# A change to a kernel

A Trainium2 kernel in raw Bass. Each change is traced through the code before it is run; then its result is given, and at the end why.

## The inputs

The reference program's inputs, by name, type and shape:

~~~text
x: float32 [8192, 128]
adj: float32 [8192, 8192]
L0_gnn_h: float32 [8192, 128]
L1_gnn_W_msg: float32 [128, 128]
L1_gnn_b_msg: float32 [128]
L1_gnn_W_ih: float32 [384, 128]
L1_gnn_W_hh: float32 [384, 128]
L1_gnn_b_ih: float32 [384]
L1_gnn_b_hh: float32 [384]
~~~

## The kernel

This version passes the check below. Lines that stand in the diff are not repeated here, as marked.

~~~python
from contextlib import ExitStack
import concourse.bass as bass
from concourse import mybir
FP32 = mybir.dt.float32
FP32R = mybir.dt.float32r
ALU = mybir.AluOpType
ACT = mybir.ActivationFunctionType
P = 128
N = 8192
CH = 512
JT = 4
NC = N // CH
GW = JT * CH
RAW = 4
SPL = 2
HT = JT // 2
HALF = HT * CH
NH = 2 * SPL
HW = JT * P
NA = NC * NC
NB = NC * (NC + 1) // 2
ALPHA = 0.1
EPS = 1e-5
MSG, I_R, I_Z, I_N, H_R, H_Z, H_N = range(7)
def gnn_program(nc, adj, x_rows, x_cols, h_cols, weights, biases, identity, out):
    x2_spill = nc.dram_tensor("x2_spill", (NC, P, CH), FP32).ap()
    part_spill = nc.dram_tensor("part_spill", (NC, P, CH), FP32).ap()
    ctx = ExitStack()
    with ctx:
        at = [-(-nc.sbuf_base // 64) * 64]
        def place(name, shape, dtype=FP32, offset=None):
            size = 4
            for n in shape[1:]:
                size *= n
            if offset is None:
                offset, at[0] = at[0], at[0] + -(-size // 64) * 64
            return nc.alloc_sbuf_tensor_at(name, shape, dtype, offset=offset)
        h1_at = at[0]
        h1_hi = place("h1_hi", [P, NC, HW], FP32R)
        h1_lo = place("h1_lo", [P, NC, HW], FP32R)
        h2_hi = place("h2_hi", [P, NC, HW], FP32R)
        h2_lo_at = at[0]
        h2_lo = place("h2_lo", [P, NC, HW], FP32R)
# ... lines 44 to 50 stand in the diff
        parts = place("parts", [P, 2, JT, 6])
        moments = place("moments", [P, 2, JT, 2])
        var_eps = place("var_eps", [P, 2, JT])
        rstd = place("rstd", [P, 2, JT])
        power = place("power", [P, JT])
        epsilon = place("epsilon", [P, JT])
        tenth = place("tenth", [P, 1])
        carrier = place("carrier", [P, 1])
        act_carrier = place("act_carrier", [P, 1])
        xc_in = place("xc_in", [P, CH])
        hc_in = place("hc_in", [P, CH])
        x_mix = place("x_mix", [P, CH])
        x2 = place("x2", [P, CH])
        normed = place("normed", [P, HW])
        part_out = place("part_out", [P, CH])
        assert at[0] <= nc.sbuf_usable_end
        at[0] = h1_at
        w_raw = place("w_raw", [P, 7, P])
        w_hi = place("w_hi", [P, 7, P], FP32R)
        w_lo = place("w_lo", [P, 7, P], FP32R)
        part_in = place("part_in", [P, CH])
        agg = place("agg", [P, CH])
        agg_hi = place("agg_hi", [P, CH], FP32R)
        agg_lo = place("agg_lo", [P, CH], FP32R)
        msg = place("msg", [P, CH])
        msg_hi = place("msg_hi", [P, CH], FP32R)
        msg_lo = place("msg_lo", [P, CH], FP32R)
        h2_sum = place("h2_sum", [P, HW])
        state = place("state", [P, CH])
        state_hi = place("state_hi", [P, CH], FP32R)
        state_lo = place("state_lo", [P, CH], FP32R)
        reset = place("reset", [P, CH])
        update = place("update", [P, CH])
        new = place("new", [P, CH])
        pre_a = place("pre_a", [P, CH])
        pre_b = place("pre_b", [P, CH])
        diff = place("diff", [P, CH])
        mixed = place("mixed", [P, CH])
        gru = place("gru", [P, CH])
        x2_in = place("x2_in", [P, CH])
        result = place("result", [P, CH])
        assert at[0] <= h1_at + 2 * 4 * NC * HW
        def bank(name, shape):
            return ctx.enter_context(nc.psum_tensor(name, shape, FP32))
        acc = bank("acc", [P, 2 * CH])
        acc2 = bank("acc2", [P, CH])
        turned = bank("turned", [P, CH])
        g_r = bank("g_r", [P, CH])
        g_z = bank("g_z", [P, CH])
        g_in = bank("g_in", [P, CH])
        g_hn = bank("g_hn", [P, CH])
        def sem(name):
            return ctx.enter_context(nc.semaphore(name))
        x_landed = [sem(f"x_landed{i}") for i in range(4)]
        raw_landed = [sem(f"raw_landed{i}") for i in range(RAW)]
        const_landed = sem("const_landed")
        cols_landed = sem("cols_landed")
        cols_used = sem("cols_used")
        power_set = sem("power_set")
        hi_ready = sem("hi_ready")
        lo_ready = sem("lo_ready")
        adj_used = sem("adj_used")
        parts_ready = sem("parts_ready")
# ... lines 114 to 119 stand in the diff
        mix_half = sem("mix_half")
        mix_ready = sem("mix_ready")
        x2_ready = sem("x2_ready")
        x2_stored = sem("x2_stored")
        x2_turned = sem("x2_turned")
        part_ready = sem("part_ready")
        part_stored = sem("part_stored")
        w_landed = sem("w_landed")
        w_hi_ready = sem("w_hi_ready")
        w_ready = sem("w_ready")
        bias_ready = sem("bias_ready")
        part_landed = sem("part_landed")
        sum_ready = sem("sum_ready")
        state_turned = sem("state_turned")
        state_out = sem("state_out")
        state_hi_ready = sem("state_hi_ready")
        state_ready = sem("state_ready")
        agg_out = sem("agg_out")
        agg_hi_ready = sem("agg_hi_ready")
        agg_ready = sem("agg_ready")
        msg_done = sem("msg_done")
        msg_out = sem("msg_out")
        msg_hi_ready = sem("msg_hi_ready")
        msg_ready = sem("msg_ready")
        gates_done = sem("gates_done")
        reset_ready = sem("reset_ready")
        update_ready = sem("update_ready")
        pre_a_ready = sem("pre_a_ready")
        pre_ready = sem("pre_ready")
        new_ready = sem("new_ready")
        diff_ready = sem("diff_ready")
        mixed_ready = sem("mixed_ready")
        gru_ready = sem("gru_ready")
        x2_landed = sem("x2_landed")
        result_ready = sem("result_ready")
        out_stored = sem("out_stored")
        def row(t, k):
# ... lines 157 to 170 stand in the diff
                    sp.wait_ge(mix_ready, c)
                sp.dma_start(xc_in[:, :], row(x_cols, c)).then_inc(cols_landed, 16)
                sp.dma_start(hc_in[:, :], row(h_cols, c)).then_inc(cols_landed, 16)
            def store_x2(k):
                sp.wait_ge(x2_ready, k + 1)
                sp.dma_start(row(x2_spill, k), x2[:, :]).then_inc(x2_stored, 16)
            def store_part(k):
                sp.wait_ge(part_ready, k)
                sp.dma_start(row(part_spill, k), part_out[:, :]).then_inc(part_stored, 16)
            for q in range(4):
# ... lines 181 to 214 stand in the diff
            pool.memset(epsilon[:, :], EPS).then_inc(power_set, 1)
            pool.memset(tenth[:, :], ALPHA).then_inc(power_set, 1)
            def inverse_deviation(n, b):
                pool.wait_ge(moments_ready, n + 1)
                pool.tensor_tensor(var_eps[:, b, :], moments[:, b, :, 1], epsilon[:, :], ALU.add).then_inc(eps_added, 1)
                pool.wait_ge(eps_added, n + 1)
                pool.tensor_tensor(rstd[:, b, :], var_eps[:, b, :], power[:, :], ALU.pow).then_inc(rstd_ready, 1)
            def mix(c):
                if not isinstance(c, int):
                    pool.wait_ge(x2_ready, c)
                pool.wait_ge(cols_landed, 32 * (c + 1))
                pool.tensor_tensor(x_mix[:, :], hc_in[:, :], tenth[:, 0:1].to_broadcast([P, CH]), ALU.mult)\
                    .then_inc(mix_half, 1)
                pool.wait_ge(mix_half, c + 1)
                pool.tensor_tensor(x_mix[:, :], x_mix[:, :], xc_in[:, :], ALU.add).then_inc(mix_ready, 1)
            pool.wait_ge(power_set, 3)
            for q in range(NC):
                inverse_deviation(q, q % 2)
            mix(0)
            with pool.Fori(1, NC) as c:
                inverse_deviation(NC + c - 1, 0)
                mix(c)
            inverse_deviation(2 * NC - 1, 0)
            pool.wait_ge(adj_used, 2 * NA)
            pool.memset(part_in[:, :], 0.0).then_inc(part_landed, 16)
# ... lines 240 to 262 stand in the diff
                    table[:, bass.ds(k, 1), :].rearrange("p o n -> p (o n)")
                act.activation(to, normed[:, :], ACT.Relu).then_inc(h_hi_ready, 1)
            def part_evac(k):
                act.wait_ge(adj_used, 2 * NC * (k + 1))
# ... lines 267 to 277 stand in the diff
                    if q == 0:
                        if isinstance(c, int):
                            if c >= 2:
                                part_evac(c - 1)
                        else:
                            part_evac(c - 1)
                    if q == (1 if isinstance(c, int) else 3):
                        h_hi(NC + c - 1, h2_hi, c - 1)
            chunk(1)
            chunk(2)
            with act.Fori(3, NC) as c:
                chunk(c)
            part_evac(NC - 1)
            h_hi(2 * NC - 1, h2_hi, NC - 1)
            act.wait_ge(x2_stored, 16 * NC)
            act.wait_ge(part_stored, 16 * (NC - 1))
# ... lines 294 to 305 stand in the diff
            def msg_part(k):
                act.wait_ge(msg_done, k + 1)
# ... lines 308 to 317 stand in the diff
                act.activation(act_carrier[:, :], tenth[:, :], ACT.Copy)
            def state_part(k):
# ... lines 320 to 376 stand in the diff
            def statistics(n, rows, b):
                for t in range(JT):
                    last = dve.bn_stats(parts[:, b, t, :], rows[:, t * P:(t + 1) * P])
                last.then_inc(parts_ready, 1)
                dve.wait_ge(parts_ready, n + 1)
                dve.memset(carrier[:, :], 0.0)
                for t in range(JT):
# ... lines 384 to 390 stand in the diff
                    last = dve.tensor_scalar(normed[:, t * P:(t + 1) * P], rows[:, t * P:(t + 1) * P],
                                             moments[:, b, t, 0:1], rstd[:, b, t:t + 1], ALU.subtract, ALU.mult)
                last.then_inc(normed_ready, 1)
            def h_lo(n, hi_table, lo_table, k):
                dve.wait_ge(h_hi_ready, n + 1)
                if isinstance(k, int):
                    hi, lo = hi_table[:, k, :], lo_table[:, k, :]
                else:
                    hi = hi_table[:, bass.ds(k, 1), :].rearrange("p o n -> p (o n)")
                    lo = lo_table[:, bass.ds(k, 1), :].rearrange("p o n -> p (o n)")
                dve.scalar_tensor_tensor(lo, normed[:, :], 0.0, hi.bitcast(FP32), ALU.max, ALU.subtract)\
                    .then_inc(h_ready, 1)
# ... lines 403 to 418 stand in the diff
                if not isinstance(k, int) or k:
                    dve.wait_ge(x2_stored, 16 * k)
                src = acc[:, CH * (k % 2):CH * (k % 2) + CH] if isinstance(k, int) else \
                    acc[:, bass.ds(CH * (k % 2), CH)]
                dve.scalar_tensor_tensor(x2[:, :], src, 1.0 - ALPHA, x_mix[:, :], ALU.mult, ALU.add)\
                    .then_inc(x2_ready, 1)
            def x2_statistics(k):
                dve.wait_ge(x2_turned, k + 1)
                statistics(NC + k, turned[:, :], 0)
            def chunk(c):
                early = isinstance(c, int)
                for q in range(NC):
                    lo_part(NC * c + q, q % RAW)
                    if q == 0:
                        x2_evac(c - 1)
                    if q == 1:
                        x2_statistics(c - 1)
                    if q == (1 if early else 2):
                        normalise(NC + c - 1, turned[:, :], 0)
                    if q == (1 if early else 3):
                        h_lo(NC + c - 1, h2_hi, h2_lo, c - 1)
            chunk(1)
            chunk(2)
            with dve.Fori(3, NC) as c:
                chunk(c)
            x2_evac(NC - 1)
            x2_statistics(NC - 1)
            normalise(2 * NC - 1, turned[:, :], 0)
            h_lo(2 * NC - 1, h2_hi, h2_lo, NC - 1)
            dve.wait_ge(const_landed, 32)
            dve.tensor_tensor(gate_bias[:, :], bias[:, I_R:I_Z + 1], bias[:, H_R:H_Z + 1], ALU.add)\
                .then_inc(bias_ready, 1)
            dve.wait_ge(w_hi_ready, 1)
            dve.tensor_tensor(w_lo[:, :, :], w_raw[:, :, :], w_hi[:, :, :].bitcast(FP32), ALU.subtract)\
                .then_inc(w_ready, 1)
            def agg_evac(k, blocks_done):
                dve.wait_ge(adj_used, 2 * blocks_done)
                if isinstance(k, int):
                    src = acc[:, CH * (k % 2):CH * (k % 2) + CH]
                else:
                    src = acc[:, bass.ds(CH * (k % 2), CH)]
                dve.wait_ge(part_landed, 16 * (k + 1))
                dve.tensor_tensor(agg[:, :], src, part_in[:, :], ALU.add).then_inc(agg_out, 1)
                dve.wait_ge(agg_hi_ready, k + 1)
                dve.tensor_tensor(agg_lo[:, :], agg[:, :], agg_hi[:, :].bitcast(FP32), ALU.subtract)\
                    .then_inc(agg_ready, 1)
            def msg_split(k):
# ... lines 466 to 521 stand in the diff
            def product(to, w_hi, w_lo, m_hi, m_lo, start):
                pe.matmul(to, w_hi, m_hi, start=start, stop=False, skip_group_check=True)
                pe.matmul(to, w_lo, m_hi, start=False, stop=False, skip_group_check=True)
                return pe.matmul(to, w_hi, m_lo, start=False, stop=False, skip_group_check=True)
            def aggregate(to, hi_table, lo_table, q, h, moving, start):
                for t in range(h * HT, (h + 1) * HT):
                    tile = slice(t * P, (t + 1) * P)
                    last = product(to, hi_table[:, q, tile], lo_table[:, q, tile], *moving(t), start and t == 0)
                return last
            def static_slot(slot):
                return lambda t: (adj_hi[:, slot, t * CH:(t + 1) * CH], adj_lo[:, slot, t * CH:(t + 1) * CH])
            def turn(src, ready, count, done):
                pe.wait_ge(ready, count)
                for t in range(JT):
# ... lines 536 to 545 stand in the diff
                def layer1(q, h):
                    return aggregate(acc[:, bass.ds(bank1, CH)], h1_hi, h1_lo, q, h, static_slot(q % SPL), q == 0)
# ... lines 548 to 554 stand in the diff
                    pe.wait_ge(part_ready, c - 1)
                pe.wait_ge(h_ready, NC + 1)
                for h in range(2):
# ... lines 558 to 564 stand in the diff
                            layer2(q, h)
                        layer1(q, h).then_inc(adj_used, 1)
            turn(x2, x2_ready, NC, x2_turned)
            def gates(k):
                pe.wait_ge(state_ready, k + 1)
                for to, w in ((g_r, H_R), (g_z, H_Z), (g_hn, H_N)):
                    product(to[:, :], w_hi[:, w, :], w_lo[:, w, :], state_hi[:, :], state_lo[:, :], True)
                pe.wait_ge(msg_ready, k + 1)
                for to, w in ((g_r, I_R), (g_z, I_Z), (g_in, I_N)):
                    last = product(to[:, :], w_hi[:, w, :], w_lo[:, w, :], msg_hi[:, :], msg_lo[:, :], w == I_N)
                last.then_inc(gates_done, 1)
            def message(k):
                pe.wait_ge(agg_ready, k + 1)
                product(acc2[:, :], w_hi[:, MSG, :], w_lo[:, MSG, :], agg_hi[:, :], agg_lo[:, :], True)\
                    .then_inc(msg_done, 1)
            def turn_state(k):
                turn(h2_sum, sum_ready, k + 1, state_turned)
            pe.wait_ge(part_ready, NC - 1)
            done_reg = pe.alloc_register("pe_done")
            last_reg = pe.alloc_register("pe_last")
            before_reg = pe.alloc_register("pe_before")
# ... lines 586 to 594 stand in the diff
                    pe.wait_ge(h_ready, NC + q + 1)
                    hi, lo = (a[:, :, :].rearrange("p s n -> p (s n)") for a in (adj_hi, adj_lo))
# ... lines 597 to 618 stand in the diff
            gates(NC - 1)
def kernel(x, adj, L0_gnn_h, L1_gnn_W_msg, L1_gnn_b_msg, L1_gnn_W_ih, L1_gnn_W_hh, L1_gnn_b_ih, L1_gnn_b_hh):
    import numpy as np
    import concourse.bacc as bacc
    from concourse.bass_utils import run_bass_kernel_spmd
    a = np.asarray
    blocks = a(adj).reshape(NC, CH, NC, JT, P).transpose(0, 2, 4, 3, 1)[:, ::-1].reshape(NA, P, GW)
    arrays = {
        "adj_in": blocks,
        "x_rows_in": a(x).reshape(NC, JT, P, P).transpose(0, 2, 1, 3).reshape(NC, P, HW),
        "x_cols_in": a(x).reshape(NC, CH, P).transpose(0, 2, 1),
        "h_cols_in": a(L0_gnn_h).reshape(NC, CH, P).transpose(0, 2, 1),
        "weights_in": np.concatenate([a(L1_gnn_W_msg), a(L1_gnn_W_ih), a(L1_gnn_W_hh)], 0).reshape(7, P, P).transpose(2, 0, 1),
        "biases_in": np.concatenate([a(L1_gnn_b_msg), a(L1_gnn_b_ih), a(L1_gnn_b_hh)], 0).reshape(7, P).transpose(1, 0),
        "identity_in": np.eye(P, dtype=np.float32),
    }
    arrays = {name: np.ascontiguousarray(v) for name, v in arrays.items()}
    nc = bacc.Bacc("TRN2", target_bir_lowering=False, num_devices=1)
    args = [nc.dram_tensor(name, v.shape, FP32, kind="ExternalInput").ap() for name, v in arrays.items()]
    out = nc.dram_tensor("out_cols", (NC, P, CH), FP32, kind="ExternalOutput").ap()
    gnn_program(nc, *args, out)
    r = run_bass_kernel_spmd(nc, [arrays], core_ids=[0])
    return np.ascontiguousarray(a(r.results[0]["out_cols"]).transpose(0, 2, 1).reshape(N, P))
~~~

## The check

Each version is built for the chip and then run in the instruction-level simulator with its race detector on. The run must end, and the outputs must be finite and agree with the reference within bounds. A version can fail by a data race, a semaphore race, a deadlock, NaN or inf, wrong values, a read of memory that it has not written, or a refusal by the build. The simulator fills memory that was never written with NaN and refuses most reads of bytes that still belong to an earlier tile. The race detector takes semaphore waits and drains, with what follows from them, as order. Queue order serves between TensorE's matmuls and transposes, except in the row-tile case below; on another engine it does not order a compute instruction's write after an earlier compute instruction's read, whatever the distance. It also counts as data races, when nothing orders them, two engines on one PSUM bank and 32-partition quadrant, reads included; two matmuls from different row tiles of one tiling mode into one bank and quadrant; and two Pool instructions in which different Q7 cores both read or both write the same 16 partitions, the cores being counted from each operand's start partition. A wait on an engine's compute instruction covers its earlier compute instructions. Most reads of SBUF or PSUM bytes last written under another tensor's name are refused, padding included.

## Change 1, to the kernel above

~~~diff
--- before.py
+++ after.py
@@ -44,7 +44,9 @@
         x_in = place("x_in", [P, NC, HW], offset=h2_lo_at)
         raw = place("raw", [P, RAW, GW])
         adj_hi = place("adj_hi", [P, SPL, GW], FP32R)
+        adj_lo_at = at[0]
         adj_lo = place("adj_lo", [P, SPL, GW], FP32R)
+        h1_now = place("h1_now", [P, 2, HW], offset=adj_lo_at + 4 * (SPL * GW - 2 * HW))
         ident = place("ident", [P, P])
         bias = place("bias", [P, 7])
         gate_bias = place("gate_bias", [P, 2])
@@ -114,6 +116,7 @@
         moments_ready = sem("moments_ready")
         eps_added = sem("eps_added")
         rstd_ready = sem("rstd_ready")
+        h1_now_ready = sem("h1_now_ready")
         normed_ready = sem("normed_ready")
         h_hi_ready = sem("h_hi_ready")
         h_ready = sem("h_ready")
@@ -157,14 +160,47 @@
             return t[k] if isinstance(k, int) else t[bass.ds(k, 1)].rearrange("o p n -> (o p) n")
         def group(table, k):
             return table[:, k, :] if isinstance(k, int) else table[:, bass.ds(k, 1), :].rearrange("p o n -> p (o n)")
+        def row_of(eng, turn):
+            r = (turn // 2 + (turn % 2) * (NC - 1 - 2 * (turn // 2))) % NC
+            return r if isinstance(turn, int) else eng.snap(r)
+        def rows_of_pass_b(eng, name, split, first, second, third):
+            last = eng.alloc_register(name + "_last")
+            before = eng.alloc_register(name + "_before")
+            first_at = eng.alloc_register(name + "_first_at")
+            second_at = eng.alloc_register(name + "_second_at")
+            third_at = eng.alloc_register(name + "_third_at")
+            for register, value in ((last, 0), (before, 0), (first_at, NC), (second_at, NB), (third_at, NB)):
+                eng.reg_mov(register, value)
+            with eng.Fori(0, NB // RAW) as m4:
+                for u in range(RAW):
+                    m = RAW * m4 + u
+                    split(m, u)
+                    with eng.If(m == eng.snap(second_at)):
+                        second(last, before)
+                    with eng.If(m == eng.snap(third_at)):
+                        third(last, before)
+                        eng.reg_mov(before, eng.snap(last))
+                        eng.reg_mov(last, eng.snap(last) + 1)
+                    with eng.If(m == eng.snap(first_at)):
+                        first(last, before)
+                        blocks = eng.snap(NC - row_of(eng, eng.snap(last) + 1))
+                        eng.reg_mov(second_at, m + 2 - (blocks < 2))
+                        eng.reg_mov(third_at, m + 3 - (blocks < 2) - (blocks < 3))
+                        eng.reg_mov(first_at, m + blocks)
         block = ctx.enter_context(nc.Block())
         @block.sync
         def _(sp):
             def load_x(q):
                 sp.dma_start(x_in[:, q, :], x_rows[q]).then_inc(x_landed[q % 4], 16)
             def load_block(c, q):
-                if not isinstance(c, int) or q >= RAW:
-                    sp.wait_ge(lo_ready, 2 * (NC * c + q - RAW + 1))
+                before = NC * c + q - RAW
+                if isinstance(c, int):
+                    if 0 <= before < NC:
+                        sp.wait_ge(adj_used, 2 * (before + 1))
+                    if before >= NC:
+                        sp.wait_ge(lo_ready, 2 * (before - NC + 1))
+                else:
+                    sp.wait_ge(lo_ready, 2 * (before - NC + 1))
                 sp.dma_start(raw[:, q % RAW, :], adj[NC * c + NC - 1 - q]).then_inc(raw_landed[q % RAW], 16)
             def load_cols(c):
                 if not isinstance(c, int):
@@ -181,34 +217,49 @@
                 load_x(q)
             for q in range(NC):
                 load_block(0, q)
-                if q >= 4:
-                    load_x(q)
+                if q + 4 < NC:
+                    load_x(q + 4)
             load_cols(0)
             sp.dma_start(ident[:, :], identity).then_inc(const_landed, 16)
             sp.dma_start(bias[:, :], biases).then_inc(const_landed, 16)
-            with sp.Fori(1, NC) as c:
+            def chunk(c):
                 for q in range(NC):
                     load_block(c, q)
                     if q == 6:
                         store_x2(c - 1)
-                        with sp.If(c >= 2):
+                        if not isinstance(c, int):
                             store_part(c - 1)
                     if q == 8:
                         load_cols(c)
+            chunk(1)
+            with sp.Fori(2, NC) as c:
+                chunk(c)
+            block_reg = sp.alloc_register("block_reg")
+            left_reg = sp.alloc_register("left_reg")
+            turn_reg = sp.alloc_register("turn_reg")
+            sp.reg_mov(block_reg, 0)
+            sp.reg_mov(left_reg, NC)
+            sp.reg_mov(turn_reg, 0)
+            def load_next(m, u):
+                sp.wait_ge(lo_ready, 2 * (NA - NC + m - RAW + 1))
+                sp.dma_start(raw[:, u, :], row(adj, sp.snap(block_reg))).then_inc(raw_landed[u], 16)
+                sp.reg_mov(block_reg, sp.snap(block_reg) + 1)
+                sp.reg_mov(left_reg, sp.snap(left_reg) - 1)
+                with sp.If(sp.snap(left_reg) == 0):
+                    turn = sp.snap(turn_reg) + 1
+                    sp.reg_mov(turn_reg, turn)
+                    r = row_of(sp, turn)
+                    sp.reg_mov(block_reg, NC * r)
+                    sp.reg_mov(left_reg, NC - r)
+            for u in range(RAW):
+                load_next(u, u)
             store_x2(NC - 1)
             store_part(NC - 1)
             sp.wait_ge(adj_used, 2 * NA)
             sp.dma_start(w_raw[:, :, :], weights).then_inc(w_landed, 16)
-            block_reg = sp.alloc_register("block_reg")
-            sp.reg_mov(block_reg, 0)
-            with sp.Fori(0, NB // RAW) as m4:
+            with sp.Fori(1, NB // RAW) as m4:
                 for u in range(RAW):
-                    b = sp.snap(block_reg)
-                    sp.wait_ge(lo_ready, 2 * (NA + RAW * m4 + u - RAW + 1))
-                    sp.dma_start(raw[:, u, :], adj[bass.ds(b, 1)].rearrange("o p n -> (o p) n"))\
-                      .then_inc(raw_landed[u], 16)
-                    r = b // NC
-                    sp.reg_mov(block_reg, b + 1 + r * ((b + 1 - (NC - 1) * r) // NC))
+                    load_next(RAW * m4 + u, u)
         @block.gpsimd
         def _(pool):
             pool.memset(power[:, :], -0.5).then_inc(power_set, 1)
@@ -240,23 +291,41 @@
             pool.memset(result[:, :], 0.0).then_inc(out_stored, 16)
             pool.wait_ge(h_ready, 2 * NC)
             def sum_state(k):
-                hi = group(h2_hi, k).bitcast(FP32)
-                lo = group(h2_lo, k).bitcast(FP32)
+                r = row_of(pool, k)
+                hi = group(h2_hi, r).bitcast(FP32)
+                lo = group(h2_lo, r).bitcast(FP32)
                 if not isinstance(k, int):
                     pool.wait_ge(state_turned, k)
                 pool.tensor_tensor(h2_sum[:, :], hi, lo, ALU.add).then_inc(sum_ready, 1)
+            def add_x2(k):
+                pool.wait_ge(x2_landed, 16 * (k + 1))
+                pool.wait_ge(out_stored, 16 * (k + 1))
+                pool.wait_ge(gru_ready, k + 1)
+                pool.tensor_tensor(result[:, :], gru[:, :], x2_in[:, :], ALU.add).then_inc(result_ready, 1)
             sum_state(0)
-            with pool.Fori(1, NC) as k:
+            sum_state(1)
+            with pool.Fori(2, NC) as k:
                 sum_state(k)
+                add_x2(k - 2)
+            add_x2(NC - 2)
+            add_x2(NC - 1)
         @block.scalar
         def _(act):
             def hi_part(g, slot, turn):
                 act.wait_ge(raw_landed[slot], 16 * turn)
                 for h in range(2):
-                    if not isinstance(g, int) or g >= SPL:
+                    if not isinstance(g, int) or g >= NC + SPL:
                         act.wait_ge(adj_used, 2 * (g - SPL) + h + 1)
                     half = slice(h * HALF, (h + 1) * HALF)
                     act.activation(adj_hi[:, slot % SPL, half], raw[:, slot, half], ACT.Copy).then_inc(hi_ready, 1)
+            def h1_hi_part(q):
+                act.wait_ge(normed_ready, q + 1)
+                if q >= 2:
+                    act.wait_ge(adj_used, 2 * (q - 1))
+                    act.wait_ge(h_ready, q - 1)
+                act.activation(h1_now[:, q % 2, :], normed[:, :], ACT.Relu).then_inc(h1_now_ready, 1)
+                act.wait_ge(h1_now_ready, q + 1)
+                act.activation(h1_hi[:, q, :], h1_now[:, q % 2, :], ACT.Copy).then_inc(h_hi_ready, 1)
             def h_hi(n, table, k):
                 act.wait_ge(normed_ready, n + 1)
                 to = table[:, k, :] if isinstance(k, int) else \
@@ -267,11 +336,8 @@
                 if not isinstance(k, int) or k > 1:
                     act.wait_ge(part_stored, 16 * (k - 1))
                 act.activation(part_out[:, :], acc2[:, :], ACT.Copy).then_inc(part_ready, 1)
-            h_hi(0, h1_hi, 0)
             for q in range(NC):
-                hi_part(q, q % RAW, q // RAW + 1)
-                if q + 1 < NC:
-                    h_hi(q + 1, h1_hi, q + 1)
+                h1_hi_part(q)
             def chunk(c):
                 for q in range(NC):
                     hi_part(NC * c + q, q % RAW, (NC // RAW) * c + q // RAW + 1)
@@ -294,12 +360,15 @@
             act.wait_ge(w_landed, 16)
             act.activation(w_hi[:, :, :], w_raw[:, :, :], ACT.Copy).then_inc(w_hi_ready, 1)
             def load_part(k):
-                act.dma_start(part_in[:, :], row(part_spill, k)).then_inc(part_landed, 16)
+                r = row_of(act, k)
+                act.dma_start(part_in[:, :], row(part_spill, r)).then_inc(part_landed, 16)
             def load_x2(k):
-                act.dma_start(x2_in[:, :], row(x2_spill, k)).then_inc(x2_landed, 16)
+                r = row_of(act, k)
+                act.dma_start(x2_in[:, :], row(x2_spill, r)).then_inc(x2_landed, 16)
             def store_result(k):
+                r = row_of(act, k)
                 act.wait_ge(result_ready, k + 1)
-                act.dma_start(row(out, k), result[:, :]).then_inc(out_stored, 16)
+                act.dma_start(row(out, r), result[:, :]).then_inc(out_stored, 16)
             def agg_part(k):
                 act.wait_ge(agg_out, k + 1)
                 act.activation(agg_hi[:, :], agg[:, :], ACT.Copy).then_inc(agg_hi_ready, 1)
@@ -308,10 +377,11 @@
                 act.activation(msg[:, :], acc2[:, :], ACT.Relu, bias=bias[:, MSG:MSG + 1]).then_inc(msg_out, 1)
                 act.wait_ge(msg_out, k + 1)
                 act.activation(msg_hi[:, :], msg[:, :], ACT.Copy).then_inc(msg_hi_ready, 1)
-            def gates(k):
+            def sigmoids(k):
                 act.wait_ge(gates_done, k + 1)
                 act.activation(reset[:, :], g_r[:, :], ACT.Sigmoid, bias=gate_bias[:, 0:1]).then_inc(reset_ready, 1)
                 act.activation(update[:, :], g_z[:, :], ACT.Sigmoid, bias=gate_bias[:, 1:2]).then_inc(update_ready, 1)
+            def new_state(k):
                 act.wait_ge(pre_ready, k + 1)
                 act.activation(new[:, :], pre_b[:, :], ACT.Tanh, bias=bias[:, I_N:I_N + 1]).then_inc(new_ready, 1)
                 act.wait_ge(diff_ready, k + 1)
@@ -320,57 +390,46 @@
                 act.wait_ge(state_turned, k + 1)
                 act.activation(state[:, :], turned[:, :], ACT.Copy).then_inc(state_out, 1)
                 act.activation(state_hi[:, :], turned[:, :], ACT.Copy).then_inc(state_hi_ready, 1)
-            last_reg = act.alloc_register("act_last")
-            before_reg = act.alloc_register("act_before")
-            first_reg = act.alloc_register("act_first")
-            stored_reg = act.alloc_register("act_stored")
-            act.reg_mov(stored_reg, 0)
-            act.reg_mov(last_reg, 0)
-            act.reg_mov(before_reg, 0)
-            act.reg_mov(first_reg, NC)
-            with act.Fori(0, NB // RAW) as m4:
-                for u in range(RAW):
-                    m = RAW * m4 + u
-                    hi_part(NA + m, u, NA // RAW + m4 + 1)
-                    with act.If(m == act.snap(first_reg)):
-                        with act.If(act.snap(last_reg) >= 1):
-                            msg_part(act.snap(before_reg))
-                        k = act.snap(last_reg)
-                        agg_part(k)
-                        load_part(k + 1)
-                    with act.If(m == act.snap(first_reg) + 1):
-                        with act.If(act.snap(last_reg) >= 2):
-                            store_result(act.snap(stored_reg))
-                            act.reg_mov(stored_reg, act.snap(stored_reg) + 1)
-                        with act.If(act.snap(last_reg) >= 1):
-                            load_x2(act.snap(before_reg))
-                            gates(act.snap(before_reg))
-                        k = act.snap(last_reg)
-                        state_part(k)
-                        act.reg_mov(first_reg, act.snap(first_reg) + NC - 1 - k)
-                        act.reg_mov(before_reg, k)
-                        act.reg_mov(last_reg, k + 1)
-            store_result(NC - 4)
-            load_x2(NC - 3)
-            gates(NC - 3)
-            state_part(NC - 2)
+            stored = act.alloc_register("act_stored")
+            act.reg_mov(stored, 0)
+            def first(last, before):
+                with act.If(act.snap(last) >= 1):
+                    msg_part(act.snap(before))
+                agg_part(act.snap(last))
+                load_part(act.snap(last) + 1)
+            def second(last, before):
+                with act.If(act.snap(last) >= 2):
+                    store_result(act.snap(stored))
+                    act.reg_mov(stored, act.snap(stored) + 1)
+                with act.If(act.snap(last) >= 1):
+                    load_x2(act.snap(before))
+                    sigmoids(act.snap(before))
+            def third(last, before):
+                with act.If(act.snap(last) >= 1):
+                    new_state(act.snap(before))
+                state_part(act.snap(last))
+            rows_of_pass_b(act, "act", lambda m, u: hi_part(NA + m, u, (NA + m - u) // RAW + 1), first, second, third)
             msg_part(NC - 2)
             agg_part(NC - 1)
             store_result(NC - 3)
             load_x2(NC - 2)
-            gates(NC - 2)
+            sigmoids(NC - 2)
+            new_state(NC - 2)
             state_part(NC - 1)
             msg_part(NC - 1)
             store_result(NC - 2)
             load_x2(NC - 1)
-            gates(NC - 1)
+            sigmoids(NC - 1)
+            new_state(NC - 1)
             store_result(NC - 1)
             act.wait_ge(out_stored, 16 * (NC + 1))
         @block.vector
         def _(dve):
             def lo_part(g, slot):
                 for h in range(2):
-                    dve.wait_ge(hi_ready, 2 * g + h + 1)
+                    if isinstance(g, int) and g == NC + SPL - 1 and h == 1:
+                        dve.wait_ge(adj_used, 2 * NC)
+                    dve.wait_ge(hi_ready, 2 * (g - NC) + h + 1)
                     half = slice(h * HALF, (h + 1) * HALF)
                     dve.tensor_tensor(adj_lo[:, slot % SPL, half], raw[:, slot, half],
                                       adj_hi[:, slot % SPL, half].bitcast(FP32), ALU.subtract).then_inc(lo_ready, 1)
@@ -384,7 +443,9 @@
                     last = dve.bn_aggr(moments[:, b, t, :], parts[:, b, t, :])
                 last.then_inc(moments_ready, 1)
             def normalise(n, rows, b):
-                if not isinstance(n, int) or n:
+                if isinstance(n, int) and 0 < n < NC:
+                    dve.wait_ge(h1_now_ready, n)
+                elif not isinstance(n, int) or n:
                     dve.wait_ge(h_ready, n)
                 dve.wait_ge(rstd_ready, n + 1)
                 for t in range(JT):
@@ -403,16 +464,19 @@
             def statistics_x(q):
                 dve.wait_ge(x_landed[q % 4], 16 * (q // 4 + 1))
                 statistics(q, x_in[:, q, :], q % 2)
+            def h1_lo_part(q):
+                dve.wait_ge(h_hi_ready, q + 1)
+                dve.tensor_tensor(h1_lo[:, q, :], h1_now[:, q % 2, :], h1_hi[:, q, :].bitcast(FP32), ALU.subtract)\
+                    .then_inc(h_ready, 1)
             statistics_x(0)
             statistics_x(1)
             normalise(0, x_in[:, 0, :], 0)
             for q in range(NC):
-                h_lo(q, h1_hi, h1_lo, q)
-                lo_part(q, q % RAW)
+                if q + 1 < NC:
+                    normalise(q + 1, x_in[:, q + 1, :], (q + 1) % 2)
                 if q + 2 < NC:
                     statistics_x(q + 2)
-                if q + 1 < NC:
-                    normalise(q + 1, x_in[:, q + 1, :], (q + 1) % 2)
+                h1_lo_part(q)
             def x2_evac(k):
                 dve.wait_ge(adj_used, 2 * NC * (k + 1))
                 dve.wait_ge(mix_ready, k + 1)
@@ -466,56 +530,46 @@
                 dve.wait_ge(msg_hi_ready, k + 1)
                 dve.tensor_tensor(msg_lo[:, :], msg[:, :], msg_hi[:, :].bitcast(FP32), ALU.subtract)\
                     .then_inc(msg_ready, 1)
-            def combine(k):
+            def new_input(k):
                 dve.wait_ge(reset_ready, k + 1)
                 dve.scalar_tensor_tensor(pre_a[:, :], g_hn[:, :], bias[:, H_N:H_N + 1], reset[:, :],
                                          ALU.add, ALU.mult).then_inc(pre_a_ready, 1)
                 dve.wait_ge(pre_a_ready, k + 1)
                 dve.tensor_tensor(pre_b[:, :], pre_a[:, :], g_in[:, :], ALU.add).then_inc(pre_ready, 1)
+            def combine(k):
                 dve.wait_ge(new_ready, k + 1)
                 dve.tensor_tensor(diff[:, :], state[:, :], new[:, :], ALU.subtract).then_inc(diff_ready, 1)
                 dve.wait_ge(diff_ready, k + 1)
                 dve.wait_ge(update_ready, k + 1)
                 dve.tensor_tensor(mixed[:, :], diff[:, :], update[:, :], ALU.mult).then_inc(mixed_ready, 1)
                 dve.wait_ge(mixed_ready, k + 1)
-                dve.wait_ge(out_stored, 16 * (k + 1))
                 dve.tensor_tensor(gru[:, :], mixed[:, :], new[:, :], ALU.add).then_inc(gru_ready, 1)
-                dve.wait_ge(gru_ready, k + 1)
-                dve.wait_ge(x2_landed, 16 * (k + 1))
-                dve.tensor_tensor(result[:, :], gru[:, :], x2_in[:, :], ALU.add).then_inc(result_ready, 1)
             def state_split(k):
                 dve.wait_ge(state_hi_ready, k + 1)
                 dve.tensor_tensor(state_lo[:, :], state[:, :], state_hi[:, :].bitcast(FP32), ALU.subtract)\
                     .then_inc(state_ready, 1)
-            last_reg = dve.alloc_register("dve_last")
-            before_reg = dve.alloc_register("dve_before")
-            first_reg = dve.alloc_register("dve_first")
-            dve.reg_mov(last_reg, 0)
-            dve.reg_mov(before_reg, 0)
-            dve.reg_mov(first_reg, NC)
-            with dve.Fori(0, NB // RAW) as m4:
-                for u in range(RAW):
-                    m = RAW * m4 + u
-                    lo_part(NA + m, u)
-                    with dve.If(m == dve.snap(first_reg)):
-                        with dve.If(dve.snap(last_reg) >= 1):
-                            msg_split(dve.snap(before_reg))
-                        agg_evac(dve.snap(last_reg), NA + m)
-                    with dve.If(m == dve.snap(first_reg) + 1):
-                        with dve.If(dve.snap(last_reg) >= 1):
-                            combine(dve.snap(before_reg))
-                        k = dve.snap(last_reg)
-                        state_split(k)
-                        dve.reg_mov(first_reg, dve.snap(first_reg) + NC - 1 - k)
-                        dve.reg_mov(before_reg, k)
-                        dve.reg_mov(last_reg, k + 1)
-            combine(NC - 3)
-            state_split(NC - 2)
+            ended = dve.alloc_register("dve_ended")
+            dve.reg_mov(ended, NC)
+            def first(last, before):
+                with dve.If(dve.snap(last) >= 1):
+                    msg_split(dve.snap(before))
+                agg_evac(dve.snap(last), NA + dve.snap(ended))
+                dve.reg_mov(ended, dve.snap(ended) + NC - row_of(dve, dve.snap(last) + 1))
+            def second(last, before):
+                with dve.If(dve.snap(last) >= 1):
+                    new_input(dve.snap(before))
+            def third(last, before):
+                with dve.If(dve.snap(last) >= 1):
+                    combine(dve.snap(before))
+                state_split(dve.snap(last))
+            rows_of_pass_b(dve, "dve", lambda m, u: lo_part(NA + m, u), first, second, third)
             msg_split(NC - 2)
             agg_evac(NC - 1, NA + NB)
+            new_input(NC - 2)
             combine(NC - 2)
             state_split(NC - 1)
             msg_split(NC - 1)
+            new_input(NC - 1)
             combine(NC - 1)
         @block.tensor
         def _(pe):
@@ -536,10 +590,15 @@
                     last = pe.transpose(turned[:, t * P:(t + 1) * P], src[:, t * P:(t + 1) * P], ident[:, :])
                 last.then_inc(done, 1)
             for q in range(NC):
-                pe.wait_ge(h_ready, q + 1)
-                for h in range(2):
-                    pe.wait_ge(lo_ready, 2 * q + h + 1)
-                    aggregate(acc[:, 0:CH], h1_hi, h1_lo, q, h, static_slot(q % SPL), q == 0).then_inc(adj_used, 1)
+                pe.wait_ge(h1_now_ready, q + 1)
+                pe.wait_ge(raw_landed[q % RAW], 16 * (q // RAW + 1))
+                for t in range(JT):
+                    last = pe.matmul(acc[:, 0:CH], h1_now[:, q % 2, t * P:(t + 1) * P],
+                                     raw[:, q % RAW, t * CH:(t + 1) * CH],
+                                     start=q == 0 and t == 0, stop=False, skip_group_check=True)
+                    if t % HT == HT - 1:
+                        last.then_inc(adj_used, 1)
+            pe.wait_ge(h_ready, NC)
             pe.wait_ge(const_landed, 32)
             with pe.Fori(1, NC) as c:
                 bank1 = pe.snap(CH * (c % 2))
@@ -548,7 +607,7 @@
                 def layer2(q, h):
                     return aggregate(acc2[:, :], h2_hi, h2_lo, q, h, static_slot(q % SPL), q == 0)
                 for h in range(2):
-                    pe.wait_ge(lo_ready, 2 * NC * c + h + 1)
+                    pe.wait_ge(lo_ready, 2 * NC * (c - 1) + h + 1)
                     layer1(0, h)
                 turn(x2, x2_ready, c, x2_turned)
                 with pe.If(c >= 2):
@@ -558,7 +617,7 @@
                     layer2(0, h).then_inc(adj_used, 1)
                 for q in range(1, NC):
                     for h in range(2):
-                        pe.wait_ge(lo_ready, 2 * (NC * c + q) + h + 1)
+                        pe.wait_ge(lo_ready, 2 * (NC * (c - 1) + q) + h + 1)
                         with pe.If(c > q):
                             if not h:
                                 pe.wait_ge(h_ready, NC + q + 1)
@@ -586,9 +645,10 @@
             pe.reg_mov(done_reg, 0)
             pe.reg_mov(last_reg, 0)
             pe.reg_mov(before_reg, 0)
-            with pe.Fori(0, NC) as c:
+            with pe.Fori(0, NC) as turn_no:
+                r = row_of(pe, turn_no)
                 done = pe.snap(done_reg)
-                acc_at = pe.snap(CH * (c % 2))
+                acc_at = pe.snap(CH * (turn_no % 2))
                 slots = [pe.snap(GW * ((done // 2 + i) % 2)) for i in range(2)]
                 def block_of(q):
                     j = NC - 1 - q
@@ -597,22 +657,22 @@
                     at = slots[j % 2]
                     for h in range(2):
                         pe.reg_mov(done_reg, pe.snap(done_reg) + 1)
-                        pe.wait_ge(lo_ready, 2 * NA + pe.snap(done_reg))
+                        pe.wait_ge(lo_ready, 2 * (NA - NC) + pe.snap(done_reg))
                         aggregate(acc[:, bass.ds(acc_at, CH)], h2_hi, h2_lo, q, h,
                                   lambda t: (hi[:, bass.ds(at + t * CH, CH)], lo[:, bass.ds(at + t * CH, CH)]), j == 0)\
                             .then_inc(adj_used, 1)
                 block_of(NC - 1)
-                with pe.If(c >= 1):
-                    with pe.If(c >= 2):
+                with pe.If(turn_no >= 1):
+                    with pe.If(turn_no >= 2):
                         gates(pe.snap(before_reg))
                     pe.wait_ge(w_ready, 1)
                     message(pe.snap(last_reg))
                     turn_state(pe.snap(last_reg))
                 for q in range(NC - 2, -1, -1):
-                    with pe.If(c <= q):
+                    with pe.If(r <= q):
                         block_of(q)
                 pe.reg_mov(before_reg, pe.snap(last_reg))
-                pe.reg_mov(last_reg, c)
+                pe.reg_mov(last_reg, turn_no)
             gates(NC - 2)
             message(NC - 1)
             turn_state(NC - 1)
~~~

### Trace

1. Hunks in order.
- `h1_now` aliases the tail of `adj_lo`; semaphore `h1_now_ready` is new.
- `row_of` and `rows_of_pass_b` reorder pass B's rows and split its steps over three trigger blocks.
- SP: raw-slot waits switch to `adj_used` for pass 0 and shifted `lo_ready` after it; the chunk is peeled; `load_next` follows the row order.
- Pool: `sum_state` goes through `row_of`, `sum_state(1)` is peeled, and `add_x2` writes `result`.
- ACT: `h1_hi_part` replaces the pass-0 split; `sigmoids` and `new_state` replace `gates`.
- DVE: `lo_part` counts shift by NC, `h1_lo_part` is new, `combine` is divided.
- PE: pass 0 is one FP32 matmul per tile from `h1_now` and `raw`; pass B uses `turn_no` and `r`.

2. Bytes of `h1_now`. `adj_lo` takes 2·2048·4 = 16384 bytes per partition. `h1_now` starts at 4·(4096−1024) = 12288 and has 4096 bytes. That is exactly slot 1, half 1 of `adj_lo`. Its first writer is `h1_hi_part(0)`, before any read. No growth in space.

3. Ring of `h1_now` in pass 0. ACT writes buffer q%2 after `adj_used` 2(q−1) (PE has read q−2) and `h_ready` q−1 (DVE has read q−2, itself after `h_hi_ready`, so ACT's own copy is covered). For q=2 that means 2 and 1; for q=15, 28 and 14. Clean. `normed` is read only by ACT here, and `normalise(q+1)` waits `h1_now_ready` q+1. Clean too.

4. Statistics reordering. `statistics_x(q+2)` rewrites `moments` buffer q%2, which DVE's own `normalise(q)` read. `normalise(q+1)` waited `h1_now_ready` q+1, which ACT raised after `normed_ready` q+1. The read is ordered.

5. First overwrite of the alias: `lo_part(17)`, h=1, in chunk 1 at q=1. Its waits are `adj_used` 32 and `hi_ready` 2·(17−16)+2 = 4. PE's reads are covered by 32. ACT's copy read for q=15 is covered by `h_hi_ready` 16, taken in `h1_lo_part(15)`. Are DVE's own reads of `h1_now` in `h1_lo_part(14)` and `(15)` covered? Queue order on DVE does not order a write after an earlier read, so a wait that covers both reads, such as one for `h_ready` 16, or an explicit drain is needed.
- `adj_used` 32 comes from PE's last pass-0 matmul, which waited `h1_now_ready` and `raw_landed`; `pe.wait_ge(h_ready, NC)` comes after it.
- `hi_ready` 4 comes from ACT `hi_part(17)`; ACT's highest `h_ready` wait before it is 14, in `h1_hi_part(15)`.
- `raw_landed[1]` 80 is SP's load after `adj_used` 28.
- `x2_evac(0)` at q=0 waits `adj_used` 32 and `mix_ready` 1; the latter traces back to `moments_ready` 16, raised in the trip q=13.
- `normalise(16)` waits `h_ready` 16, but only after `lo_part(17)`.
So the reads for q=14 and q=15 stay unordered with this write. That is a first data race by the detector's rule.

6. SP counts. Chunk 1 q=0: before=12, waits `adj_used` 26, which PE raises after block 12. q=4: before=16, waits `lo_ready` 2, the half pair of block 16. Chunk 2 q=0: before=28, `lo_ready` 26. PE in chunk c waits 2·16(c−1)+h+1, consistent. In pass B, `load_next(0,0)` waits 2(256−16−4+1)=474, and blocks 16..252 count 237 pairs = 474. Consistent.

7. Row order. `row_of` gives 0,15,1,14,…; block counts 16,1,15,2,… sum to 136 = NB. `first_at` starts at 16. At m=16, first(0): blocks=1, so second and third are at 17 and first at 17. At m=17, second and third run with last=0, then first(1) with blocks=15: second 19, third 20, first 32. PE at turn 1 does block 16, then message(0) and turn_state(0); at turn 2, block 17, then gates(0), which wants `state_ready` 1 and `msg_ready` 1, both supplied by DVE at m=17. No cycle appears there. For blocks=2, second=third=first=m+2, executed in the right order.

8. `gru` and `result`. Does DVE's `combine(k)` overwrite `gru` while Pool reads it? `combine(k)` waits `new_ready` k+1; ACT issues `store_result(k−1)`, waiting `result_ready` k, before `new_state(k)`. Closed by `act.wait_ge(result_ready, k + 1)`. `load_x2(k)` follows the same wait, and `add_x2` keeps the `out_stored` wait.

9. `h2_sum`, one buffer. Pool issues `sum_state(0)` then `sum_state(1)`. The wait is `if not isinstance(k, int): pool.wait_ge(state_turned, k)`. In the earlier version k=1 was the loop variable and took the wait for 1. Now k=1 is a Python int, so no wait is issued. Pool writes row 0's sum, raises `sum_ready` to 1, and at once writes row 15's sum over it. PE's `turn(h2_sum, sum_ready, 1, state_turned)` runs only in turn 1, after 17 blocks of matmuls and message(0).
Can any other line hold Pool back? Between the two calls there is none; `row_of` with an int emits no instruction. So PE's transposes read `h2_sum` with Pool's second write unordered against them. The values would also be wrong: row 0 would take row 15's state. The missing order holds on every schedule.

10. From k=2 the loop waits `state_turned` k, so the rest of the `h2_sum` sequence is ordered.

11. PE pass 0 operands: `h1_now` and `raw` are FP32, output 512 columns in one bank; start on the first tile only. Legal. `raw` slots are released by `adj_used`.

12. Ranking. Unordered pairs follow from printed lines: DVE's `h1_now` reads against its `adj_lo` write at block 17, and Pool's second `h2_sum` write against PE's transposes. The second is certain by any rule. Wrong numbers would follow only as a consequence. The forecast is a data race.

Verdict before the run: it fails with a data race (chance of passing: 3 in 100).

### Result

The version failed with a semaphore race.

~~~text
SemaphoreRace: DVE (I-2485) waits for semaphore $100 x_landed0 >= 16, which can be met by SP (I-103) (incremented it to 16) and also by SP (I-108) (incremented it to 32): on hardware the wait may pass after either.
~~~

## Why change 1 failed

Another version passed the same check. Against the failing version (the hunks that bear on the fault; 3 others are left out):

~~~diff
--- before.py
+++ after.py
@@ -13,6 +13,7 @@
 GW = JT * CH
 RAW = 4
 SPL = 2
+XS = 8
 HT = JT // 2
 HALF = HT * CH
 NH = 2 * SPL
@@ -103,7 +104,7 @@
         g_hn = bank("g_hn", [P, CH])
         def sem(name):
             return ctx.enter_context(nc.semaphore(name))
-        x_landed = [sem(f"x_landed{i}") for i in range(4)]
+        x_landed = [sem(f"x_landed{i}") for i in range(XS)]
         raw_landed = [sem(f"raw_landed{i}") for i in range(RAW)]
         const_landed = sem("const_landed")
         cols_landed = sem("cols_landed")
@@ -191,7 +192,7 @@
         @block.sync
         def _(sp):
             def load_x(q):
-                sp.dma_start(x_in[:, q, :], x_rows[q]).then_inc(x_landed[q % 4], 16)
+                sp.dma_start(x_in[:, q, :], x_rows[q]).then_inc(x_landed[q % XS], 16)
             def load_block(c, q):
                 before = NC * c + q - RAW
                 if isinstance(c, int):
@@ -294,7 +295,7 @@
                 r = row_of(pool, k)
                 hi = group(h2_hi, r).bitcast(FP32)
                 lo = group(h2_lo, r).bitcast(FP32)
-                if not isinstance(k, int):
+                if not isinstance(k, int) or k:
                     pool.wait_ge(state_turned, k)
                 pool.tensor_tensor(h2_sum[:, :], hi, lo, ALU.add).then_inc(sum_ready, 1)
             def add_x2(k):
@@ -429,6 +430,7 @@
                 for h in range(2):
                     if isinstance(g, int) and g == NC + SPL - 1 and h == 1:
                         dve.wait_ge(adj_used, 2 * NC)
+                        dve.wait_ge(h_ready, NC)
                     dve.wait_ge(hi_ready, 2 * (g - NC) + h + 1)
                     half = slice(h * HALF, (h + 1) * HALF)
                     dve.tensor_tensor(adj_lo[:, slot % SPL, half], raw[:, slot, half],
@@ -462,7 +464,7 @@
                 dve.scalar_tensor_tensor(lo, normed[:, :], 0.0, hi.bitcast(FP32), ALU.max, ALU.subtract)\
                     .then_inc(h_ready, 1)
             def statistics_x(q):
-                dve.wait_ge(x_landed[q % 4], 16 * (q // 4 + 1))
+                dve.wait_ge(x_landed[q % XS], 16 * (q // XS + 1))
                 statistics(q, x_in[:, q, :], q % 2)
             def h1_lo_part(q):
                 dve.wait_ge(h_hi_ready, q + 1)
~~~

The fault is the moved `load_x`. The first four x loads are issued ahead of the block loop, and the changed loop reads `load_block(0, q)` then `if q + 4 < NC: load_x(q + 4)`. At q=0, `before` is -4, so `load_block` waits for nothing. SP therefore issues `load_x(4)` with no wait after `load_x(0)`, and both add 16 to `x_landed[0]`. DVE's `statistics_x(0)` waits for 16, which the message says either I-103 (to 16) or I-108 (to 32) can meet. These are `load_x(0)` and `load_x(4)`, the first two DMAs in SP's order that raise `x_landed[0]`; three x loads and one block load lie between them, which fits the numbers.

The original kernel has the same four semaphores. There `load_x(4)` followed `load_block(0, 4)`, which waited `lo_ready` 2, and DVE raises that only after its x wait.

With XS = 8 the first reuse is `load_x(8)`, issued after `load_block(0, 4)` waits `adj_used` 2. PE raises that after `h1_now_ready` 1, which descends from `statistics_x(0)`. The last, `load_x(15)`, follows `adj_used` 16. This is a cure.

The deciding rule is in the message. The Trainium skill's DMA page says the same of the chip: two DMAs in flight on one semaphore can fill the count before the first has landed. On a chip, stale rows could be read and the result could be wrong (not run).

The trace in hindsight. Step 6 is where the miss lies. It counted SP's waits for `load_block` and `load_next` but never ran `load_x(q + 4)`, and step 1 does not list that line either. It was taken without checking that the x loads stayed as ordered as before. Running q=0 shows it: `if 0 <= before < NC` is false for q below 4, so loads 4 to 7 go out unguarded on the semaphores of loads 0 to 3, while `statistics_x` waits only for `16 * (q // 4 + 1)`.

Steps 5 and 9 named other faults. Recounted, both hold in the printed code, though the run stopped before showing either. The passing version has neither: `dve.wait_ge(h_ready, NC)` orders DVE's last `h1_now` reads before the aliasing write, and `if not isinstance(k, int) or k:` restores the `state_turned` wait for k=1. Step 12 ranked only those two, so its data race forecast lacked the earliest candidate.

To carry over. When a change moves a DMA issue earlier past a wait, recount for each semaphore in its ring how many loads can be in flight before the consumer's first wait. If two can be and the wait counts only one, the wait does not tell which one landed.
